# A change to a kernel

A Trainium2 kernel in raw Bass. Each change is traced through the code before it is run; then its result is given, and at the end why.

## The inputs

From the reference program:

~~~python
kernel_name = 'mk_conv_preact_d1_conv_nhwc768_r2_8650c2'
_drawn_inputs = setup_inputs
def setup_inputs(seed: int=0):
    np.random.seed(seed)
    _w = jnp.asarray
    def _rec_inputs():
        import jax
        import jax.numpy as jnp
        _gk = jax.random.key(seed)
        x = -0.0002221 + 1 * jax.random.normal(jax.random.fold_in(_gk, 1), (8, 32, 32, 384), jnp.float32)
        return x
    x = _rec_inputs()
    def _L0_conv_setup():
        import jax, jax.numpy as jnp
        import numpy as np
        DIM = 384
        NUM_BLOCKS = 4
        BLOCK = DIM // NUM_BLOCKS
        SCALE = 0.02
        def _block_mul(t, w):
            return jnp.einsum('...bd,bdk->...bk', t, w)
        key = jax.random.key(seed)
        ks = jax.random.split(key, 7)
        x = jax.random.normal(ks[0], (8, 32, 32, DIM), dtype=jnp.float32)
        w1 = SCALE * jax.random.normal(ks[1], (2, NUM_BLOCKS, BLOCK, BLOCK), dtype=jnp.float32)
        b1 = SCALE * jax.random.normal(ks[2], (2, NUM_BLOCKS, BLOCK), dtype=jnp.float32)
        w2 = SCALE * jax.random.normal(ks[3], (2, NUM_BLOCKS, BLOCK, BLOCK), dtype=jnp.float32)
        b2 = SCALE * jax.random.normal(ks[4], (2, NUM_BLOCKS, BLOCK), dtype=jnp.float32)
        lim = 1.0 / np.sqrt(DIM)
        bias_w = jax.random.uniform(ks[5], (DIM, DIM), minval=-lim, maxval=lim, dtype=jnp.float32)
        bias_b = jax.random.uniform(ks[6], (DIM,), minval=-lim, maxval=lim, dtype=jnp.float32)
        return {'x': x, 'w1': w1, 'b1': b1, 'w2': w2, 'b2': b2, 'bias_w': bias_w, 'bias_b': bias_b}
    _L0_conv_all = _L0_conv_setup()
    _L0_conv_in = {k: v for k, v in _L0_conv_all.items() if k in ('w1', 'b1', 'w2', 'b2', 'bias_w', 'bias_b')}
    del _L0_conv_all
    return {'x': x, 'L0_conv_w1': _L0_conv_in['w1'], 'L0_conv_b1': _L0_conv_in['b1'], 'L0_conv_w2': _L0_conv_in['w2'], 'L0_conv_b2': _L0_conv_in['b2'], 'L0_conv_bias_w': _L0_conv_in['bias_w'], 'L0_conv_bias_b': _L0_conv_in['bias_b']}
def setup_inputs(seed=0):
    import zlib
    import numpy as np
    out = dict(_drawn_inputs(seed))
    spreads = {}
    factors = {'L0_conv_b1': 8.0}
    for name, (base, spread) in spreads.items():
        noise = np.random.default_rng([zlib.crc32(name.encode()), seed]).standard_normal(out[name].shape)
        drawn = base * np.exp(spread * noise) if base else spread * noise
        out[name] = jnp.asarray(drawn.astype(out[name].dtype))
    for name, factor in factors.items():
        out[name] = (out[name] * factor).astype(out[name].dtype)
    return out
~~~

## The kernel

This version passes the check below. Parts that the changes do not touch are left out, as marked.

~~~python
import numpy as np
import concourse.bass as bass
from concourse import mybir
from contextlib import ExitStack
BATCHES, SIDE, CH = 8, 32, 384
# ... lines 6 to 12 stand in the diff
def fourier_tables():
    w = np.arange(SIDE)
    width = np.zeros((2, 4, SIDE, 2, 2, 2, 16))
    for kind in range(2):
        for j in range(2):
            first = kind == 0 and j == 0
            for kw in range(17):
                c = np.cos(2 * np.pi * kw * w / SIDE) / ROOT
                s = -np.sin(2 * np.pi * kw * w / SIDE) / ROOT
                t = width[kind, 2 * j:2 * j + 2]
                half = np.sqrt(0.5)
                if kw in (0, 16):
                    x = kw // 16
                    if first:
# ... lines 27 to 51 left out
    rows = height.reshape(SIDE, TILES, 2, 2)
# ... lines 53 to 74 left out
    back = width.copy()
    back[..., 0:15] *= 2
    width = width.reshape(2, 128, 2, 64)
    back = back.reshape(2, 128, 2, 64)
    inv = np.zeros((3, 128, 128))
    for n, (kind, odd) in enumerate(((0, 0), (1, 0), (1, 1))):
        r, i = back[kind, :, 0].T, back[kind, :, 1].T
        inv[n] = np.concatenate([i, r] if odd else [r, i])
    const = np.zeros((2, TILES, 2, 2))
    for t in range(TILES):
        got = width[0 if t == 0 else 1].sum(0).reshape(2, 2, 2, 16)[..., 15]
        const[:, t] = np.where(np.abs(got) < 1e-9, 0, got)
# ... lines 87 to 102 stand in the diff
Z_EVAC = 2.0 ** -7
H_EVAC = 1 / H_SCALE
# ... lines 105 to 111 stand in the diff
    TAB16[_name] = (TAB16W, TAB16W + _wide)
    TAB16W += _wide
def constants():
    width, hgt, xf, xi, inv, const = fourier_tables()
    own, block3 = group_tables()
    tab = np.zeros((128, TABW))
    tab16 = np.zeros((128, TAB16W))
# ... lines 119 to 121 left out
    put("width", width.reshape(2, 128, 128).transpose(1, 0, 2))
# ... lines 123 to 125 left out
    put("heightT", H_SCALE * np.concatenate([hgt[0].T, hgt[1].T], axis=1))
# ... lines 127 to 147 left out
    return tab, np.stack([high, low], axis=1), marks.astype(np.float16)
def spectral_block_kernel(nc, x, w1, b1, b1h, w2, w2t, b2, bias_wt, bias_b, tab_d, tab16_d, marks_d, out):
# ... lines 150 to 154 left out
    AX = mybir.AxisListType
    ctx = ExitStack()
    with ctx:
        def sb(name, shape, dt=f32):
            return ctx.enter_context(nc.sbuf_tensor(name, shape, dt))
        def sem(name):
# ... lines 161 to 167 stand in the diff
        r = sb("r", [128, 2, 9, CH], f16)
        rho = sb("rho", [128, 2, BLOCKS, 2, 2, 512], f16)
        rhoX = sb("rhoX", [128, 2, BLOCKS, 2, 32], f16)
        g = sb("g", [128, TILES, CH])
        tab = sb("tab", [128, TABW])
        tab16 = sb("tab16", [128, 2, TAB16W], f16)
        w1R = sb("w1R", [128, 2, BLOCKS, 2, BC], f16)
        w1I = sb("w1I", [128, 2, BLOCKS, 2, BC], f16)
# ... lines 176 to 193 stand in the diff
        peaks1 = sb("peaks1", [128, 2])
        peaks2 = sb("peaks2", [128, 3])
        power = sb("power", [128, 2])
# ... lines 197 to 202 left out
        def view(buf, at, rows, *dims):
            n = int(np.prod(dims))
            names = "abcd"[:len(dims)]
            flat = buf[0:rows, :, :].rearrange("k t c -> k (t c)")[:, at:at + n]
            return flat.rearrange(f"k ({' '.join(names)}) -> k {' '.join(names)}", **dict(zip(names, dims)))
        w1raw = view(o_sb, 0, 128, BLOCKS, 2, BC)
        biasraw = view(o_sb, 768, 128, 3, CH)
        w2raw = view(o_sb, 1920, 128, BLOCKS, 2, BC)
        w2f = view(g, 0, 128, BLOCKS, 4, BC)
        w2T = view(g, 1536, BC, BLOCKS, 2, BC + 3)
        banks = [ctx.enter_context(nc.psum_tensor(f"bank{i}", [128, 512], f32)) for i in range(8)]
# ... lines 214 to 219 stand in the diff
        tables_in = sem("tables_in")
        w1_in = sem("w1_in")
# ... lines 222 to 227 left out
        w1r_ready = sem("w1r_ready")
# ... lines 229 to 240 left out
        y_prod = sem("y_prod")
        y_raw = sem("y_raw")
        y_sq = sem("y_sq")
        mean_prod = sem("mean_prod")
        var_prod = sem("var_prod")
        dve_step = sem("dve_step")
        std_ready = sem("std_ready")
# ... lines 248 to 253 stand in the diff
        spec_prod = sem("spec_prod")
        spec_sum = sem("spec_sum")
# ... lines 256 to 258 left out
        rhoh_ready = sem("rhoh_ready")
        rhol_ready = sem("rhol_ready")
        rhoB_ready = sem("rhoB_ready")
        g_prod = sem("g_prod")
        gr_ready = sem("gr_ready")
        gi_ready = sem("gi_ready")
# ... lines 265 to 271 stand in the diff
            return tab16[0:rows, :, TAB16[name][0]:TAB16[name][1]]
        width = T("width").rearrange("k (a m) -> k a m", a=2)
        height = T("height").rearrange("k s (a m) -> k s a m", a=2)
        heightT = T("heightT").rearrange("k s (a m) -> k s a m", a=2)
# ... lines 276 to 282 stand in the diff
        def w1_loads():
            for q in range(3):
# ... lines 285 to 288 left out
        def b1_loads():
            yield b1s[:, 0:2, :], b1h.rearrange("(o h) n -> o h n", o=1).to_broadcast([128, 2, CH])
            for ri in range(2):
                yield b1s[64 * ri:64 * ri + 64, 2, :], b1[ri].rearrange("(o b) n -> o (b n)", o=1).to_broadcast([64, CH])
# ... lines 293 to 306 left out
        def mark_loads():
            for blk in range(BLOCKS):
# ... lines 309 to 315 stand in the diff
            return rho[0:BC, s, 2 * half:2 * half + 2, :, :, :].rearrange("k b a x m -> k (b a) x m")[:, :, 0, t:512:4]
        def rho_blocks(s, half):
            return rho[0:BC, s, 2 * half:2 * half + 2, :, :, :].rearrange("k b a x (c p) -> k (b a) x c p", p=16)
        def rho_x(s, j, bank):
            bs = slice(2 * (j - 8), 2 * (j - 8) + 2)
            src = bank[0:BC, 0:264].rearrange("k (c m) -> k c m", m=66)
            ab = rho[0:BC, s, bs, :, :, :].rearrange("k b a x m -> k (b a x m)")[:, 15:4096:16].rearrange("k (c m) -> k c m", m=64)
            return ab, rhoX[0:BC, s, bs, :, 15:32:16].rearrange("k b a m -> k (b a) m"), src[:, :, 0:64], src[:, :, 64:66]
# ... lines 324 to 329 left out
        def _(sp):
            def load(b, p):
                for h in range(2):
                    sp.dma_start(x_sb[p][:, 4 * h:4 * h + 4, :].rearrange("p t c -> p (t c)"),
                                 x[b, :, h * 4 * CH:(h + 1) * 4 * CH]).then_inc(x_loaded[p][h], 16)
            sp.dma_start(tab[:, 0:WIDTH_COLS], tab_d[:, 0:WIDTH_COLS]).then_inc(width_in, 16)
            load(0, 0)
            sp.dma_start(b1small[:, :], b1.rearrange("a b n -> (a b) n")).then_inc(w1_in, 16)
            sp.wait_ge(w1_zeroed, 1)
            for dst, src in w1_loads():
                sp.dma_start(dst, src).then_inc(w1_in, 16)
            sp.dma_start(tab[:, WIDTH_COLS:TABW], tab_d[:, WIDTH_COLS:TABW]).then_inc(consts_in, 16)
            sp.wait_ge(zeroed, N_ZERO)
            with nc.allow_non_contiguous_dma(reason="one column of 96 per block"):
                for dst, src in w2_loads():
                    sp.dma_start(dst, src).then_inc(w2_in, 16)
            for dst, src in bias_loads():
                sp.dma_start(dst, src).then_inc(bias_in, 16)
            sp.dma_start(tab16[:, :, :], tab16_d).then_inc(tables_in, 16)
            for dst, src in b1_loads():
                sp.dma_start(dst, src).then_inc(b1_in, 16)
            load(1, 1)
            for dst, src in mark_loads():
                sp.dma_start(dst, src).then_inc(marks_in, 16)
            def store(b):
                for h in range(2):
# ... lines 356 to 365 stand in the diff
                sp.wait_ge(stored[h], 16 * BATCHES + 16)
        @block.tensor
        def _(pe):
            def mm(o, lhsT, rhs, start, stop, **kw):
# ... lines 370 to 412 stand in the diff
                        pe.wait_ge(zh_ready, 9 * b + u - 2)
                        pe.wait_ge(zl_ready, 9 * b + u - 2)
                    bank = b_bank[u % 3]
                    if u < 8:
                        t, half = u // 2, u % 2
                        for k in range(2):
                            blk = 2 * half + k
                            K = 128 if blk < 3 else BC
                            o = bank[:, 192 * k:192 * k + 192]
                            for part, w in ((0, w1R), (1, w1I)):
                                S = [y[p][0:K, s, blk, part, t:512:4] for s in range(2)]
                                W = [w[0:K, s, blk, :, :].rearrange("k a n -> k (a n)") for s in range(2)]
                                last = mm3(o, S, W, part == 0, part == 1)
                    else:
                        for part in range(2):
                            for blk in range(BLOCKS):
                                K = 128 if blk < 3 else BC
                                S = [y[p][0:K, s, blk, :, :].rearrange("k a n -> k (a n)")[:, 15:1024:16] for s in range(2)]
                                W = [w1R[0:K, s, blk, part, :] for s in range(2)]
                                last = mm3(bank[64 * part:64 * part + 64, 96 * blk:96 * blk + 96], S, W, True, True)
                    last.then_inc(z_prod, 1)
            def p3(b, u, first):
                if first and u == 0:
                    pe.wait_ge(tables_in, 16)
                    pe.wait_ge(w2_forms, 2)
                if u == 0:
                    pe.wait_ge(gr_ready, 8 * b + 8)
                elif u == 1:
                    pe.wait_ge(gi_ready, 8 * b + 8)
                elif u == 2:
                    pe.wait_ge(gi_ready, 8 * b + 6)
                else:
                    pe.wait_ge(spec_sum, 9 * b + u - 2)
                pe.wait_ge(zh_ready, 9 * b + u + 1)
                pe.wait_ge(zl_ready, 9 * b + u + 1)
                rows = 96 if u in (6, 7) else 128
# ... lines 449 to 466 stand in the diff
                            last = mm3(bank[0:BC, 128 * c:128 * c + 128], [r[0:K, s, j, BC * c:BC * c + BC] for s in range(2)],
                                       [heightT[0:K, s, j // 6, :] for s in range(2)], True, True)
                    else:
                        for c in range(2):
                            blk = 2 * (j - 8) + c
                            last = mm3(bank[0:BC, 132 * c:132 * c + 132], [r[:, s, 8, BC * blk:BC * blk + BC] for s in range(2)],
                                       [xi[:, s, :] for s in range(2)], True, True)
                    last.then_inc(rho_prod, 1)
            def c2_bias(b, p, gi, first):
                if first and gi == 0:
# ... lines 477 to 480 left out
                elif gi % 2:
                    pe.wait_ge(gr_ready, 8 * b + 8 + (gi - 3) + 2)
# ... lines 483 to 487 left out
            def c2_rho(b, gi, first):
# ... lines 489 to 492 left out
                bank = c_bank[gi % 3]
                for blk in range(BLOCKS):
                    parts = [(bank[:, BC * blk:BC * blk + BC], rho[:, :, blk, ri, part, 128 * q:128 * q + 128], ri, 2 * part + ri) for ri in range(2)]
                    if gi == 1:
                        parts += [(bank[0:32, BC * blk:BC * blk + BC], rhoX[:, :, blk, ri, :], ri, ri) for ri in range(2)]
                    for o, S, ri, w in parts:
                        K = BC + 3 if ri == 0 else BC
                        mm(o, S[0:K, 0], w2s[0:K, 0, blk, w, :], False, False, skip_group_check=True)
                        mm(o, S[0:K, 0], w2s[0:K, 1, blk, w, :], False, False, skip_group_check=True)
                        last = mm(o, S[0:BC, 1], w2s[0:BC, 0, blk, w, :], False, blk == BLOCKS - 1 and o is parts[-1][0], skip_group_check=True)
                last.then_inc(g_prod, 1)
            def p6(b):
                for t in range(TILES):
                    if t >= 3:
                        pe.wait_ge(o_ready, 8 * b + 8 + t - 2)
                    pe.wait_ge(gr_ready, 8 * b + 8 + 2 * (t // 2) + 2)
                    pe.wait_ge(gi_ready, 8 * b + 8 + 2 * (t // 2) + 2)
                    mm(b_bank[t % 3][:, 0:CH], inv[:, 0 if t == 0 else 1 + t % 2, :], g[:, t, :], True, True).then_inc(o_prod, 1)
            def image(b, p, more=True, first=False):
# ... lines 512 to 523 stand in the diff
                pe.wait_ge(rhol_ready, 10 * b + 10)
                for gi in range(8):
                    if gi >= 3:
                        c2_bias(b, p, gi, first)
                    if gi == 1:
                        pe.wait_ge(rhoB_ready, 4 * b + 4)
                    c2_rho(b, gi, first)
                    if gi == 1 and more:
                        mean(b + 1)
                    if gi == 3 and more:
# ... lines 534 to 540 stand in the diff
                for blk in range(BLOCKS):
                    M = BC + 3 if k == 0 else BC
                    last = mm(c_bank[k][0:M, 96 * blk:96 * blk + 96], w2T[:, blk, k, 0:M], w2raw[0:BC, blk, 1, :], True, True)
                last.then_inc(w2_prod, 1)
# ... lines 545 to 547 left out
            image(0, 0, first=True)
            with pe.Fori(1, BATCHES - 2, 2) as b:
                for p in range(2):
                    image(b + p, 1 - p)
            image(BATCHES - 1, 1, more=False)
        @block.gpsimd
        def _(pool):
# ... lines 555 to 559 left out
            def all_peak(own, over_all):
                nc.gpsimd.partition_all_reduce(over_all, own, 128, bass.bass_isa.ReduceOp.max).then_inc(peak_reduced, 1)
            pool.wait_ge(peak_ready, 1)
            all_peak(extreme[:, 0:2], peaks1[:, :])
# ... lines 564 to 567 left out
            do(nc.gpsimd.tensor_scalar(w2f[0:BC, :, 1, :], w2raw[0:BC, :, 1, :], -1.0, None, ALU.mult))
            do(nc.gpsimd.tensor_scalar(w2f[BC:BC + 3, :, 0, :], w2raw[BC:BC + 3, :, 0, :], rowscale[BC:BC + 3, :], None, ALU.mult))
            pool.wait_ge(second_largest, 2)
            do(nc.gpsimd.tensor_copy(extreme[BC:BC + 3, 4:5], extreme[BC:BC + 3, 2:3]))
            do(nc.gpsimd.memset(extreme[BC:BC + 3, 2:3], 0.0))
            pool.wait_ge(s1_ready, 1)
            do(nc.gpsimd.tensor_tensor(extreme[:, 2:5], extreme[:, 2:5], coef[:, 2:5], ALU.mult))
            do(nc.gpsimd.tensor_scalar(extreme[:, 3:5], extreme[:, 3:5], s1[:, :], None, ALU.mult))
            all_peak(extreme[:, 2:5], peaks2[:, :])
        @block.scalar
# ... lines 578 to 599 stand in the diff
                bank = c_bank[(2 * q) % 3]
                nc.scalar.activation(g[0:64, 2 * q, :], bank[0:64, 0:CH], ACT.Copy, scale=unscale[0:64, :]).then_inc(gr_ready, 1)
                nc.scalar.activation(g[64:128, 2 * q + 1, :], bank[64:128, 0:CH], ACT.Copy, scale=unscale[64:128, :]).then_inc(gr_ready, 1)
            def r_high(b, u):
                rows = 96 if u in (6, 7) else 128
                act.wait_ge(spec_sum, 9 * b + u + 1)
                nc.scalar.activation(r[0:rows, 0, u, :], rsum[0:rows, u, :], ACT.Relu).then_inc(rh_ready, 1)
            def weight_high(dst, src, scale, ready):
                nc.scalar.activation(dst[0], src, ACT.Copy, scale=scale).then_inc(ready, 1)
            def copy_b(b):
                act.wait_ge(rhoh_ready, 10 * b + 8)
                for half in range(2):
                    v = rho_blocks(0, half)
                    nc.scalar.activation(v[:, :, 1, :, 0:15], v[:, :, 0, :, 0:15], ACT.Copy).then_inc(rhoB_ready, 1)
            def image(b, p, more=True, first=False):
                for u in range(9):
                    act.wait_ge(z_prod, 9 * b + u + 1)
# ... lines 617 to 623 stand in the diff
                        act.wait_ge(s2_ready, 1)
                        weight_high(*bias_parts, bias_ready)
                    if first and m == 4:
# ... lines 627 to 633 stand in the diff
                    if j < 8:
                        nc.scalar.activation(rho_ab(0, j), bank[0:BC, :].rearrange("k (c m) -> k c m", m=128), ACT.Copy, scale=H_EVAC).then_inc(rhoh_ready, 1)
                    else:
                        xab, xc, src_ab, src_c = rho_x(0, j, bank)
                        nc.scalar.activation(xc, src_c, ACT.Copy, scale=H_EVAC)
                        nc.scalar.activation(xab, src_ab, ACT.Copy, scale=H_EVAC).then_inc(rhoh_ready, 1)
                copy_b(b)
                if more:
                    square(b + 1, 0)
                    square(b + 1, 1)
# ... lines 644 to 650 stand in the diff
                    y_high(b + 1, 1 - p, 0)
                    y_high(b + 1, 1 - p, 1)
# ... lines 653 to 674 stand in the diff
                for p in range(2):
                    image(b + p, 1 - p)
            image(BATCHES - 1, 1, more=False)
        @block.vector
        def _(dve):
            def stat(b, k):
                dve.wait_ge(dve_step, NSTEP * b + k)
            def step(ins):
# ... lines 683 to 739 stand in the diff
            def spectrum_sum(b, u):
                rows = 96 if u in (6, 7) else 128
                dve.wait_ge(spec_prod, 9 * b + u + 1)
                nc.vector.scalar_tensor_tensor(out=rsum[0:rows, u, :], in0=c_bank[u % 3][0:rows, 0:CH], scalar=H_EVAC,
                                               in1=b1s[0:rows, 2 if u == 8 else u % 2, :], op0=ALU.mult, op1=ALU.add).then_inc(spec_sum, 1)
            def r_low(b, u):
                rows = 96 if u in (6, 7) else 128
                dve.wait_ge(spec_sum, 9 * b + u + 1)
                dve.wait_ge(rh_ready, 9 * b + u + 1)
                nc.vector.scalar_tensor_tensor(out=r[0:rows, 1, u, :], in0=rsum[0:rows, u, :], scalar=0.0, in1=r[0:rows, 0, u, :],
                                               op0=ALU.max, op1=ALU.subtract).then_inc(rl_ready, 1)
            def g_imag(b, q):
                dve.wait_ge(g_prod, 8 * b + 2 * q + 2)
                bank = c_bank[(2 * q + 1) % 3]
                nc.vector.tensor_scalar(g[64:128, 2 * q, :], bank[0:64, 0:CH], unscale[0:64, :], None, ALU.mult).then_inc(gi_ready, 1)
                nc.vector.tensor_scalar(g[0:64, 2 * q + 1, :], bank[64:128, 0:CH], unscale[64:128, :], None, ALU.mult).then_inc(gi_ready, 1)
            def image(b, p, more=True, first=False):
                for u in range(9):
# ... lines 758 to 781 stand in the diff
                        if j == 8:
                            dve.wait_ge(rhol_ready, 10 * b + 8)
                        xab, xc, src_ab, src_c = rho_x(1, j, bank)
                        hab, hc, _, _ = rho_x(0, j, bank)
                        low(xc, src_c, H_EVAC, hc)
                        low(xab, src_ab, H_EVAC, hab).then_inc(rhol_ready, 1)
# ... lines 788 to 790 left out
                if more:
                    channel_means(b + 1)
                g_imag(b, 0)
                if more:
                    moments(b + 1)
                g_imag(b, 1)
                if more:
                    scales(b + 1)
                    y_low(b + 1, 1 - p, 0)
                    y_low(b + 1, 1 - p, 1)
# ... lines 801 to 807 stand in the diff
                    if t % 4 == 0:
                        dve.wait_ge(stored[t // 4], 16 * b + 16)
                    bank = b_bank[t % 3]
                    nc.vector.tensor_tensor(o_sb[:, t, 0:288].rearrange("p (i q) -> p i q", q=3), bank[:, 0:288].rearrange("p (i q) -> p i q", q=3),
                                            x_sb[p][:, t, :].rearrange("p (i q) -> p i q", q=4)[:, :, 0:3], ALU.add)
                    nc.vector.tensor_tensor(o_sb[:, t, 288:384].rearrange("p (i c) -> p i c", c=3), bank[:, 288:384].rearrange("p (i c) -> p i c", c=3),
# ... lines 814 to 820 stand in the diff
            nc.vector.memset(mg[:, :], 0.0).then_inc(stored[0], 16)
            nc.vector.memset(nt[:, :], 0.0).then_inc(stored[1], 16)
# ... lines 823 to 827 left out
            def scale_of(k, peaks, out):
                dve.wait_ge(peak_reduced, k + 1)
                do(nc.vector.tensor_reduce(power[:, k:k + 1], peaks, AX.X, ALU.max))
# ... lines 831 to 835 left out
            def first_scale():
                dve.wait_ge(zeroed, N_ZERO)
# ... lines 838 to 841 left out
                nc.vector.tensor_tensor(extreme[:, 0:2], extreme[:, 0:2], coef[:, 0:2], ALU.mult).then_inc(peak_ready, 1)
                scale_of(0, peaks1[:, :], s1[:, :])
                nc.vector.tensor_copy(nt[:, 1:2], s1[:, :]).then_inc(s1_ready, 1)
# ... lines 845 to 847 left out
            def weight_low(dst, src, scale, ready):
                dve.wait_ge(ready, 1)
                low(dst[1], src, scale, dst[0]).then_inc(ready, 1)
            def second_forms():
# ... lines 852 to 857 left out
                nc.vector.tensor_tensor(w2f[0:BC, :, 3, :], w2raw[0:BC, :, 0, :], v_bank[0:BC], ALU.subtract).then_inc(w2_forms, 1)
                nc.vector.tensor_scalar(w2f[BC:BC + 3, :, 2, :], w2raw[BC:BC + 3, :, 1, :], rowscale[BC:BC + 3, :], None, ALU.mult).then_inc(w2_forms, 1)
            def largest_weight():
                dve.wait_ge(w2_forms, 2)
                nc.vector.tensor_reduce(extreme[0:BC + 3, 2:3], w2f[0:BC + 3, :, :, :], AX.XYZ, ALU.max, apply_absolute_value=True).then_inc(second_largest, 1)
            def largest_bias():
                dve.wait_ge(bias_in, 16 * N_BIAS)
                nc.vector.tensor_reduce(extreme[:, 3:4], biasraw[:, :, :], AX.XY, ALU.max, apply_absolute_value=True).then_inc(second_largest, 1)
            def second_scales():
                scale_of(1, peaks2[:, :], s2[:, :])
                do(nc.vector.scalar_tensor_tensor(out=s12h[:, :], in0=s1[:, :], scalar=0.5, in1=s2[:, :], op0=ALU.mult, op1=ALU.mult))
                do(nc.vector.tensor_scalar(sbias[:, :], s12h[:, :], 1 / Y_SCALE, None, ALU.mult))
                do(nc.vector.tensor_copy(w2scale[:, :], s2[:, :]))
                do(nc.vector.tensor_copy(w2scale[96:128, :], s12h[96:128, :]))
                nc.vector.reciprocal(unscale[:, :], s12h[:, :]).then_inc(s2_ready, 1)
# ... lines 873 to 884 stand in the diff
                    image(b + p, 1 - p)
            image(BATCHES - 1, 1, more=False)
def rows_of_tiles():
    return np.array([[h for q in (2 * t, 2 * t + 1) for h in ((0, SIDE // 2) if q == 0 else (q, SIDE - q))] for t in range(TILES)])
def kernel(x, L0_conv_w1, L0_conv_b1, L0_conv_w2, L0_conv_b2, L0_conv_bias_w, L0_conv_bias_b):
    import concourse.bacc as bacc
    from concourse.bass_utils import run_bass_kernel_spmd
    rows = rows_of_tiles()
    x = np.asarray(x)
    order = np.array([[96 * ct + 3 * i + q if q < 3 else 288 + 3 * i + ct for i in range(32) for q in range(4)] for ct in range(3)]).ravel()
    xt = x[:, rows.T][..., order]
    xt = np.ascontiguousarray(xt.transpose(0, 1, 3, 2, 4)).reshape(BATCHES, 128, TILES * CH)
# ... lines 897 to 916 left out
~~~

## The check

Each version is built for the chip and then run in the instruction-level simulator with its race detector on. The run must end, and the outputs must be finite and agree with the reference within bounds. A version can fail by a data race, a semaphore race, a deadlock, NaN or inf, wrong values, a read of memory that it has not written, or a refusal by the build. The simulator fills memory that was never written with NaN and refuses most reads of bytes that still belong to an earlier tile.

## Change 1, to the kernel above

~~~diff
--- before.py
+++ after.py
@@ -6,7 +6,8 @@
 BLOCKS, BC = 4, 96
 GROUP = 12
 TILES = 8
-KT = 4
+NT = 3
+KT = NT + 1
 PIX = SIDE * SIDE
 GN_EPS = 1e-5
 ROOT = float(np.sqrt(SIDE))
@@ -87,16 +88,13 @@
     return width, hgt.reshape(2, 128, 128), xf.reshape(128, 128), xi.reshape(128, 132), inv, const.reshape(64)
 def group_tables():
     own = np.zeros((128, 128))
-    block3 = np.zeros((BC, 2, 128))
+    block3 = np.zeros((128, 128))
     for a in range(128):
         for b in range(128):
             if a % 4 < 3 and b % 4 < 3 and (a // 4 * 3 + a % 4) // GROUP == (b // 4 * 3 + b % 4) // GROUP:
                 own[a, b] = 1 / GROUP
-    for n in range(BC):
-        for m in range(BC):
-            if n % 32 // 4 == m % 32 // 4:
-                block3[n, 0, 4 * (m % 32) + 3] = 1 / GROUP
-                block3[n, 1, m] = 1 / GROUP
+            if a % 4 == 3 and b % 4 == 3 and a // 16 == b // 16:
+                block3[a, b] = 1 / GROUP
     return own, block3
 Y_SCALE = 64.0
 H_SCALE = 32.0
@@ -105,7 +103,7 @@
 W_TOP = 8.0
 TAB, TAB16 = {}, {}
 TABW = TAB16W = 0
-for _name, _wide in (("width", 256), ("inv", 384), ("own", 128), ("block3", 256), ("const", 64), ("rowscale", 1), ("coef", 5)):
+for _name, _wide in (("width", 256), ("inv", 384), ("own", 128), ("block3", 128), ("const", 64), ("rowscale", 1), ("coef", 5)):
     TAB[_name] = (TABW, TABW + _wide)
     TABW += _wide
 for _name, _wide in (("height", 256), ("xf", 128), ("xi", 132), ("heightT", 256)):
@@ -161,7 +159,7 @@
             return ctx.enter_context(nc.semaphore(name))
         x_sb = [sb(f"x_sb{p}", [128, TILES, CH]) for p in range(2)]
         o_sb = sb("o_sb", [128, TILES, CH])
-        yraw = sb("yraw", [128, KT, 2, 512])
+        yraw = sb("yraw", [128, NT, 2, 512])
         y = [sb(f"y{p}", [128, 2, KT, 2, 512], f16) for p in range(2)]
         z = sb("z", [128, 2, 9, CH], f16)
         rsum = sb("rsum", [128, 9, CH])
@@ -176,18 +174,18 @@
         biasw = sb("biasw", [128, 2, 3, CH], f16)
         w2s = sb("w2s", [128, 2, BLOCKS, 4, BC], f16)
         b1s = sb("b1s", [128, 3, CH])
-        sumsq = sb("sumsq", [128, KT])
-        mc = sb("mc", [128, KT])
-        xs1 = sb("xs1", [128, KT, 64])
-        xs2 = sb("xs2", [128, KT, 64])
-        sX = sb("sX", [128, KT])
-        mg = sb("mg", [128, KT])
-        dev = sb("dev", [128, KT])
-        qv = sb("qv", [128, KT])
-        var = sb("var", [128, KT])
-        std_t = sb("std_t", [128, KT])
-        rstd = sb("rstd", [128, KT])
-        nt = sb("nt", [128, KT])
+        sumsq = sb("sumsq", [128, NT])
+        mc = sb("mc", [128, NT + 1])
+        xs1 = sb("xs1", [128, NT, 64])
+        xs2 = sb("xs2", [128, NT, 64])
+        sX = sb("sX", [128, NT])
+        mg = sb("mg", [128, NT])
+        dev = sb("dev", [128, NT])
+        qv = sb("qv", [128, NT + 1])
+        var = sb("var", [128, NT])
+        std_t = sb("std_t", [128, NT])
+        rstd = sb("rstd", [128, NT])
+        nt = sb("nt", [128, NT])
         junk = sb("junk", [128, 960])
         extreme = sb("extreme", [128, 5])
         b1small = sb("b1small", [2 * BLOCKS, BC])
@@ -214,6 +212,7 @@
         y_bank = banks[0:2]
         b_bank = banks[2:5]
         c_bank = banks[5:8]
+        rho_bank = [*b_bank, y_bank[1]]
         x_loaded = [[sem(f"x_loaded{p}{h}") for h in range(2)] for p in range(2)]
         width_in = sem("width_in")
         consts_in = sem("consts_in")
@@ -248,6 +247,7 @@
         scale_ready = sem("scale_ready")
         yh_ready = sem("yh_ready")
         yl_ready = sem("yl_ready")
+        y3_ready = sem("y3_ready")
         z_prod = sem("z_prod")
         zh_ready = sem("zh_ready")
         zl_ready = sem("zl_ready")
@@ -265,7 +265,9 @@
         o_prod = sem("o_prod")
         o_ready = sem("o_ready")
         stored = [sem(f"stored{h}") for h in range(2)]
-        NSTEP = 20
+        Y_ITEMS = 2 * NT
+        MEANS, MOMENTS, VAR_READ, CENTRED = 4, 14, 15, 22
+        NSTEP = 22
         def T(name, rows=128):
             if name in TAB:
                 return tab[0:rows, TAB[name][0]:TAB[name][1]]
@@ -276,7 +278,7 @@
         xf, xi = T("xf"), T("xi")
         inv = T("inv").rearrange("k (a m) -> k a m", a=3)
         own = T("own")
-        block3 = T("block3", rows=BC).rearrange("k (a m) -> k a m", a=2)
+        block3 = T("block3")
         const = T("const")
         rowscale = T("rowscale")
         coef = T("coef")
@@ -309,7 +311,7 @@
                 yield rho[BC:BC + 3, 0, blk, 0, :, :].rearrange("k a m -> k (a m)"), marks_d[:, 0:1024]
                 yield rhoX[BC:BC + 3, 0, blk, 0, :], marks_d[:, 1024:1056]
         N_W1, N_B1, N_W2, N_BIAS, N_MARK = (len(list(loads())) for loads in (w1_loads, b1_loads, w2_loads, bias_loads, mark_loads))
-        N_ZERO = 7
+        N_ZERO = 6
         WIDTH_COLS = 256
         def rho_ab(s, j):
             t, half = j // 2, j % 2
@@ -356,10 +358,19 @@
                     sp.wait_ge(o_ready, 8 * b + 8 + 4 * h + 4)
                     sp.dma_start(out[b, :, h * 4 * CH:(h + 1) * 4 * CH],
                                  o_sb[:, 4 * h:4 * h + 4, :].rearrange("p t c -> p (t c)")).then_inc(stored[h], 16)
+            def block3_rows(b, p):
+                for c in range(NT):
+                    sp.wait_ge(yh_ready, NT * b + c + 1)
+                    sp.wait_ge(yl_ready, NT * b + c + 1)
+                    sp.dma_start(y[p][32 * c:32 * c + 32, :, NT, :, :].rearrange("k s a n -> k s (a n)"),
+                                 y[p][3:128:4, :, c, :, :].rearrange("k s a n -> k s (a n)")).then_inc(y3_ready, 16)
+            block3_rows(0, 0)
             with sp.Fori(0, BATCHES - 3, 2) as b:
                 for p in range(2):
+                    block3_rows(b + p + 1, 1 - p)
                     store(b + p)
                     load(b + p + 2, p)
+            block3_rows(BATCHES - 1, 1)
             for p in range(2):
                 store(BATCHES - 2 + p)
             for h in range(2):
@@ -370,43 +381,42 @@
                 return nc.tensor.matmul(o, lhsT, rhs, start=start, stop=stop, **kw)
             def p1(b, p, m, first=False):
                 ct, h = m // 2, m % 2
-                rows = 128 if ct < 3 else BC
                 if m >= 2 or not first:
-                    pe.wait_ge(y_raw, 8 * b + m - 1)
+                    pe.wait_ge(y_raw, Y_ITEMS * b + m - 1)
                 if m == 0 and not first:
-                    pe.wait_ge(dve_step, NSTEP * (b - 1) + 13)
+                    pe.wait_ge(dve_step, NSTEP * (b - 1) + VAR_READ)
                 if ct == 0:
                     pe.wait_ge(x_loaded[p][h], (b - p) * 8 + 16)
                 for i in range(4):
                     t = 4 * h + i
-                    src = x_sb[p][:, t, 128 * ct:128 * ct + 128] if ct < 3 else x_sb[p][:, t, 3:CH:4]
-                    last = mm(y_bank[h][0:rows, 128 * i:128 * i + 128], src, width[:, 0 if t == 0 else 1, :], True, True)
+                    src = x_sb[p][:, t, 128 * ct:128 * ct + 128]
+                    last = mm(y_bank[h][:, 128 * i:128 * i + 128], src, width[:, 0 if t == 0 else 1, :], True, True)
                 last.then_inc(y_prod, 1)
             def group_mean(src, at):
-                mm(y_bank[0][:, at + 3:at + 4], block3[:, 1, :], src[0:BC, 3:4], True, True)
-                mm(y_bank[0][:, at:at + 3], own, src[:, 0:3], True, False)
-                return mm(y_bank[0][:, at:at + 3], block3[:, 0, :], src[0:BC, 3:4].to_broadcast([BC, 3]), False, True)
+                mm(y_bank[0][:, at:at + NT], own, src[:, 0:NT], True, False)
+                return mm(y_bank[0][:, at:at + NT], block3, src[:, NT:NT + 1].to_broadcast([128, NT]), False, True)
             def mean(b):
-                pe.wait_ge(y_raw, 8 * b + 8)
-                pe.wait_ge(dve_step, NSTEP * b + 3)
+                pe.wait_ge(y_raw, Y_ITEMS * (b + 1))
+                pe.wait_ge(dve_step, NSTEP * b + MEANS)
                 group_mean(mc, 0).then_inc(mean_prod, 1)
             def variance(b):
-                pe.wait_ge(dve_step, NSTEP * b + 12)
+                pe.wait_ge(dve_step, NSTEP * b + MOMENTS)
                 group_mean(qv, 8).then_inc(var_prod, 1)
             def mm3(o, S, W, start, stop, **kw):
                 mm(o, S[0], W[0], start, False, **kw)
                 mm(o, S[0], W[1], False, False, **kw)
                 return mm(o, S[1], W[0], False, stop, **kw)
             def c1(b, p, first):
-                pe.wait_ge(yh_ready, 4 * b + 2)
-                pe.wait_ge(yl_ready, 4 * b + 2)
+                pe.wait_ge(yh_ready, NT * b + 2)
+                pe.wait_ge(yl_ready, NT * b + 2)
                 if first:
                     pe.wait_ge(w1r_ready, 2)
                     pe.wait_ge(w1i_ready, 4)
                 for u in range(9):
                     if u == 1:
-                        pe.wait_ge(yh_ready, 4 * b + 4)
-                        pe.wait_ge(yl_ready, 4 * b + 4)
+                        pe.wait_ge(yh_ready, NT * b + 3)
+                        pe.wait_ge(yl_ready, NT * b + 3)
+                        pe.wait_ge(y3_ready, 16 * NT * (b + 1))
                     if u < 3:
                         pe.wait_ge(o_ready, 8 * b + (7, 8, 6)[u])
                     else:
@@ -449,18 +459,21 @@
                 table = xf if u == 8 else height[:, :, u // 6, :]
                 mm3(c_bank[u % 3][0:rows, 0:CH], [table[:, s, 0:rows] for s in range(2)],
                     [z[:, s, u, :] for s in range(2)], True, True).then_inc(spec_prod, 1)
-            def p4(b):
+            def p4(b, more):
                 for j in range(10):
-                    if j < 3:
+                    if j == 3:
+                        if more:
+                            pe.wait_ge(y_raw, Y_ITEMS * (b + 2))
+                    elif j < 3:
                         pe.wait_ge(zh_ready, 9 * b + 7 + j)
                         pe.wait_ge(zl_ready, 9 * b + 7 + j)
                     else:
-                        pe.wait_ge(rhoh_ready, 10 * b + j - 2)
-                        pe.wait_ge(rhol_ready, 10 * b + j - 2)
+                        pe.wait_ge(rhoh_ready, 10 * b + j - 3)
+                        pe.wait_ge(rhol_ready, 10 * b + j - 3)
                     if j < 9:
                         pe.wait_ge(rh_ready, 9 * b + j + 1)
                         pe.wait_ge(rl_ready, 9 * b + j + 1)
-                    bank = b_bank[j % 3]
+                    bank = rho_bank[j % 4]
                     if j < 8:
                         K = 96 if j >= 6 else 128
                         for c in range(4):
@@ -512,12 +525,11 @@
                 c1(b, p, first)
                 p3(b, 0, first)
                 p3(b, 1, first)
-                for m in range(8):
-                    if more:
+                for m in range(7):
+                    if more and m < Y_ITEMS:
                         p1(b + 1, 1 - p, m)
-                    if m < 7:
-                        p3(b, m + 2, first)
-                p4(b)
+                    p3(b, m + 2, first)
+                p4(b, more)
                 for gi in range(3):
                     c2_bias(b, p, gi, first)
                 pe.wait_ge(rhoh_ready, 10 * b + 10)
@@ -534,7 +546,7 @@
                         variance(b + 1)
                 p6(b)
             pe.wait_ge(width_in, 16)
-            for m in range(8):
+            for m in range(Y_ITEMS):
                 p1(0, 0, m, first=True)
             pe.wait_ge(w2_in, 16 * N_W2)
             for k in range(2):
@@ -578,22 +590,21 @@
         def _(act):
             def y_copy(b, m):
                 ct, h = m // 2, m % 2
-                rows = 128 if ct < 3 else BC
-                act.wait_ge(y_prod, 8 * b + m + 1)
-                nc.scalar.activation(yraw[0:rows, ct, :, 256 * h:256 * h + 256].rearrange("k a (t m) -> k t a m", t=4),
-                                     y_bank[h][0:rows, :].rearrange("k (t a m) -> k t a m", t=4, a=2), ACT.Copy).then_inc(y_raw, 1)
+                act.wait_ge(y_prod, Y_ITEMS * b + m + 1)
+                nc.scalar.activation(yraw[:, ct, :, 256 * h:256 * h + 256].rearrange("k a (t m) -> k t a m", t=4),
+                                     y_bank[h][:, :].rearrange("k (t a m) -> k t a m", t=4, a=2), ACT.Copy).then_inc(y_raw, 1)
             def square(b, ct):
-                act.wait_ge(y_raw, 8 * b + 2 * ct + 2)
+                act.wait_ge(y_raw, Y_ITEMS * b + 2 * ct + 2)
                 if ct:
-                    act.wait_ge(y_sq, 4 * b + ct)
+                    act.wait_ge(y_sq, NT * b + ct)
                 nc.scalar.activation(junk[:, :].rearrange("k (a m) -> k a m", m=15),
                                      yraw[:, ct, :, :].rearrange("k a (c m) -> k (a c) m", m=16)[:, :, 0:15],
                                      ACT.Square, accum_out=sumsq[:, ct:ct + 1]).then_inc(y_sq, 1)
             def std(b):
-                act.wait_ge(dve_step, NSTEP * b + 13)
+                act.wait_ge(dve_step, NSTEP * b + VAR_READ)
                 nc.scalar.activation(std_t[:, :], var[:, :], ACT.Sqrt).then_inc(std_ready, 1)
             def y_high(b, p, ct):
-                act.wait_ge(dve_step, NSTEP * b + 20)
+                act.wait_ge(dve_step, NSTEP * b + CENTRED)
                 nc.scalar.activation(y[p][:, 0, ct, :, :], yraw[:, ct, :, :], ACT.Copy, scale=rstd[:, ct:ct + 1]).then_inc(yh_ready, 1)
             def g_real(b, q):
                 act.wait_ge(g_prod, 8 * b + 2 * q + 1)
@@ -617,7 +628,7 @@
                     nc.scalar.activation(z[:, 0, u, :], b_bank[u % 3][:, 0:CH], ACT.Copy, scale=Z_EVAC).then_inc(zh_ready, 1)
                 r_high(b, 0)
                 for m in range(8):
-                    if more:
+                    if more and m < Y_ITEMS:
                         y_copy(b + 1, m)
                     r_high(b, m + 1)
                     if first and m == 1:
@@ -627,7 +638,7 @@
                         weight_high(*w2_parts, w2_ready)
                 for j in range(10):
                     act.wait_ge(rho_prod, 10 * b + j + 1)
-                    bank = b_bank[j % 3]
+                    bank = rho_bank[j % 4]
                     if j == 8:
                         act.wait_ge(rhoh_ready, 10 * b + 8)
                         act.wait_ge(rhol_ready, 10 * b + 8)
@@ -644,7 +655,6 @@
                 g_real(b, 0)
                 if more:
                     square(b + 1, 2)
-                    square(b + 1, 3)
                 g_real(b, 1)
                 if more:
                     std(b + 1)
@@ -653,22 +663,21 @@
                 g_real(b, 2)
                 if more:
                     y_high(b + 1, 1 - p, 2)
-                    y_high(b + 1, 1 - p, 3)
                 g_real(b, 3)
             act.wait_ge(zeroed, N_ZERO)
-            nc.scalar.activation(std_t[:, :], sumsq[:, :], ACT.Copy).then_inc(gr_ready, 8)
-            for m in range(8):
+            nc.scalar.activation(std_t[:, :], sumsq[:, :], ACT.Sqrt).then_inc(gr_ready, 8)
+            for m in range(Y_ITEMS):
                 y_copy(0, m)
-            for ct in range(KT):
+            for ct in range(NT):
                 square(0, ct)
+            std(0)
             act.wait_ge(s1_ready, 1)
             weight_high(*w1_parts, w1r_ready)
             act.wait_ge(w1r_ready, 2)
             for s in range(2):
                 nc.scalar.activation(w1I[:, s, :, 1, :], w1R[:, s, :, 0, :], ACT.Copy).then_inc(w1i_ready, 1)
                 nc.scalar.activation(w1I[:, s, :, 0, :], w1R[:, s, :, 1, :], ACT.Copy, scale=-1.0).then_inc(w1i_ready, 1)
-            std(0)
-            for ct in range(KT):
+            for ct in range(NT):
                 y_high(0, 0, ct)
             image(0, 0, first=True)
             with act.Fori(1, BATCHES - 2, 2) as b:
@@ -683,57 +692,60 @@
                 ins.then_inc(dve_step, 1)
             def xcols():
                 return yraw[:, :, :, :].rearrange("k c a m -> k c (a m)")[:, :, 15:1024:16]
-            constb = const.rearrange("k (o m) -> k o m", o=1).to_broadcast([128, KT, 64])
+            constb = const.rearrange("k (o m) -> k o m", o=1).to_broadcast([128, NT, 64])
             def bc(a):
-                return a[:, :].rearrange("k (c o) -> k c o", o=1).to_broadcast([128, KT, 64])
+                return a[:, 0:NT].rearrange("k (c o) -> k c o", o=1).to_broadcast([128, NT, 64])
             def low(out, value, factor, high):
                 return nc.vector.scalar_tensor_tensor(out=out, in0=value, scalar=factor, in1=high, op0=ALU.mult, op1=ALU.subtract)
             def channel_means(b):
-                dve.wait_ge(y_raw, 8 * b + 8)
+                dve.wait_ge(y_raw, Y_ITEMS * (b + 1))
                 step(nc.vector.tensor_tensor(xs1[:, :, :], xcols(), constb, ALU.mult))
                 stat(b, 1)
-                step(nc.vector.tensor_reduce(mc[:, :], xs1[:, :, :], AX.X, ALU.add))
+                step(nc.vector.tensor_reduce(mc[:, 0:NT], xs1[:, :, :], AX.X, ALU.add))
                 stat(b, 2)
-                step(nc.vector.tensor_scalar(mc[:, :], mc[:, :], 1.0 / PIX, None, ALU.mult))
+                step(nc.vector.tensor_scalar(mc[:, 0:NT], mc[:, 0:NT], 1.0 / PIX, None, ALU.mult))
                 stat(b, 3)
+                step(nc.vector.tensor_reduce(mc[:, NT:NT + 1], mc[:, 0:NT], AX.X, ALU.add))
                 step(nc.vector.tensor_tensor(xs1[:, :, :], bc(mc), constb, ALU.mult))
-                stat(b, 4)
+                stat(b, 5)
                 step(nc.vector.tensor_tensor(xs1[:, :, :], xcols(), xs1[:, :, :], ALU.subtract))
-                stat(b, 5)
+                stat(b, 6)
                 step(nc.vector.tensor_tensor(xs2[:, :, :], xs1[:, :, :], xs1[:, :, :], ALU.mult))
-                stat(b, 6)
+                stat(b, 7)
                 step(nc.vector.tensor_reduce(sX[:, :], xs2[:, :, :], AX.X, ALU.add))
             def moments(b):
-                stat(b, 7)
-                dve.wait_ge(y_sq, 4 * b + 4)
+                stat(b, 8)
+                dve.wait_ge(y_sq, NT * (b + 1))
                 step(nc.vector.scalar_tensor_tensor(out=sX[:, :], in0=sumsq[:, :], scalar=2.0, in1=sX[:, :], op0=ALU.mult, op1=ALU.add))
                 dve.wait_ge(mean_prod, b + 1)
-                step(nc.vector.tensor_copy(mg[:, :], y_bank[0][:, 0:4]))
-                stat(b, 9)
-                step(nc.vector.tensor_tensor(dev[:, :], mc[:, :], mg[:, :], ALU.subtract))
+                step(nc.vector.tensor_copy(mg[:, :], y_bank[0][:, 0:NT]))
                 stat(b, 10)
+                step(nc.vector.tensor_tensor(dev[:, :], mc[:, 0:NT], mg[:, :], ALU.subtract))
+                stat(b, 11)
                 step(nc.vector.tensor_tensor(dev[:, :], dev[:, :], dev[:, :], ALU.mult))
-                stat(b, 11)
-                step(nc.vector.scalar_tensor_tensor(out=qv[:, :], in0=sX[:, :], scalar=1.0 / PIX, in1=dev[:, :], op0=ALU.mult, op1=ALU.add))
+                stat(b, 12)
+                step(nc.vector.scalar_tensor_tensor(out=qv[:, 0:NT], in0=sX[:, :], scalar=1.0 / PIX, in1=dev[:, :], op0=ALU.mult, op1=ALU.add))
+                stat(b, 13)
+                step(nc.vector.tensor_reduce(qv[:, NT:NT + 1], qv[:, 0:NT], AX.X, ALU.add))
             def scales(b):
                 dve.wait_ge(var_prod, b + 1)
-                step(nc.vector.tensor_scalar(var[:, :], y_bank[0][:, 8:12], GN_EPS, None, ALU.add))
+                step(nc.vector.tensor_scalar(var[:, :], y_bank[0][:, 8:8 + NT], GN_EPS, None, ALU.add))
                 dve.wait_ge(std_ready, b + 1)
                 step(nc.vector.reciprocal(rstd[:, :], std_t[:, :]))
-                stat(b, 14)
+                stat(b, 16)
                 step(nc.vector.tensor_tensor(nt[:, :], rstd[:, :], rstd[:, :], ALU.mult))
-                stat(b, 15)
+                stat(b, 17)
                 step(nc.vector.tensor_tensor(nt[:, :], nt[:, :], var[:, :], ALU.mult))
-                stat(b, 16)
+                stat(b, 18)
                 step(nc.vector.tensor_scalar(nt[:, :], nt[:, :], -0.5, 1.5, ALU.mult, ALU.add))
-                stat(b, 17)
+                stat(b, 19)
                 step(nc.vector.scalar_tensor_tensor(out=rstd[:, :], in0=rstd[:, :], scalar=Y_SCALE, in1=nt[:, :], op0=ALU.mult, op1=ALU.mult))
                 step(nc.vector.tensor_tensor(xs1[:, :, :], bc(mg), constb, ALU.mult))
-                stat(b, 19)
+                stat(b, 21)
                 step(nc.vector.tensor_tensor(xcols(), xcols(), xs1[:, :, :], ALU.subtract))
             def y_low(b, p, ct):
-                dve.wait_ge(dve_step, NSTEP * b + 20)
-                dve.wait_ge(yh_ready, 4 * b + ct + 1)
+                dve.wait_ge(dve_step, NSTEP * b + CENTRED)
+                dve.wait_ge(yh_ready, NT * b + ct + 1)
                 flat = "k a m -> k (a m)"
                 low(y[p][:, 1, ct, :, :].rearrange(flat), yraw[:, ct, :, :].rearrange(flat), rstd[:, ct:ct + 1],
                     y[p][:, 0, ct, :, :].rearrange(flat)).then_inc(yl_ready, 1)
@@ -758,24 +770,25 @@
                     dve.wait_ge(z_prod, 9 * b + u + 1)
                     dve.wait_ge(zh_ready, 9 * b + u + 1)
                     low(z[:, 1, u, :], b_bank[u % 3][:, 0:CH], Z_EVAC, z[:, 0, u, :]).then_inc(zl_ready, 1)
-                    if first and u == 4:
-                        largest_bias()
+                    if first and u == 1:
+                        largest_weight()
+                    if first and u == 5:
+                        second_scales()
                 if first:
-                    second_scales()
                     scale_b1()
                 spectrum_sum(b, 0)
                 for u in range(1, 9):
                     spectrum_sum(b, u)
                     r_low(b, u - 1)
-                    if first and u == 4:
+                    if first and u == 3:
                         weight_low(*bias_parts, bias_ready)
-                    if first and u == 7:
+                    if first and u == 6:
                         weight_low(*w2_parts, w2_ready)
                 r_low(b, 8)
                 for j in range(10):
                     dve.wait_ge(rho_prod, 10 * b + j + 1)
                     dve.wait_ge(rhoh_ready, 10 * b + j + 1)
-                    bank = b_bank[j % 3]
+                    bank = rho_bank[j % 4]
                     if j < 8:
                         low(rho_ab(1, j), bank[0:BC, :].rearrange("k (c m) -> k c m", m=128), H_EVAC, rho_ab(0, j)).then_inc(rhol_ready, 1)
                     else:
@@ -801,7 +814,6 @@
                 g_imag(b, 2)
                 if more:
                     y_low(b + 1, 1 - p, 2)
-                    y_low(b + 1, 1 - p, 3)
                 g_imag(b, 3)
                 for t in range(TILES):
                     dve.wait_ge(o_prod, 8 * b + t + 1)
@@ -814,7 +826,7 @@
                                             x_sb[p][:, t, 3:CH:4].rearrange("p (c i) -> p i c", c=3), ALU.add).then_inc(o_ready, 1)
             nc.vector.memset(w1raw[:, :, :, :], 0.0).then_inc(w1_zeroed, 1)
             for a in (w2T[:, :, 0, BC:BC + 3], w2raw[96:99, :, :, :], w2f[96:99, :, :, :], rhoX[0:BC, :, :, :, :],
-                      yraw[96:128, 3, :, :], extreme[:, :], sumsq[:, :]):
+                      extreme[:, :], sumsq[:, :]):
                 nc.vector.memset(a, 0.0).then_inc(zeroed, 1)
             nc.vector.memset(qv[:, :], 0.0).then_inc(o_ready, 8)
             nc.vector.memset(dev[:, :], 0.0).then_inc(gi_ready, 8)
@@ -873,12 +885,12 @@
             first_scale()
             channel_means(0)
             moments(0)
+            largest_bias()
             weight_low(*w1_parts, w1r_ready)
             scales(0)
-            for ct in range(KT):
+            for ct in range(NT):
                 y_low(0, 0, ct)
             second_forms()
-            largest_weight()
             image(0, 0, first=True)
             with dve.Fori(1, BATCHES - 2, 2) as b:
                 for p in range(2):
~~~

### Trace

1. The hunks in order.
 - Constants: `NT = 3`, `KT = NT + 1`.
 - `group_tables`: `block3` becomes one 128x128 matrix, so its `tab` slice is 128 columns, not 256.
 - `yraw` and the statistics buffers shrink to NT columns, with `mc` and `qv` at NT + 1. `y` keeps KT.
 - `rho_bank` is the three `b_bank` banks plus `y_bank[1]`.
 - New semaphore `y3_ready`. Step constants are 4, 14, 15, 22; `NSTEP` is 22; `N_ZERO` is 6.
 - SP: `block3_rows` DMAs fill tile NT of `y`.
 - PE: `p1` runs six items, `group_mean` uses two matmuls, `c1` waits on `y3_ready`, and `p4` rotates four banks.
 - ACT: six copies, three squares, and `std(0)` moved ahead of the w1 weight work. The first dummy activation uses Sqrt.
 - DVE: renumbered steps. `largest_bias` and `largest_weight` move, as do `second_scales` and the low weight parts. The `yraw` memset goes.

2. Group matrices. Column 4i+3 of tile ct holds channel 288+3i+ct (from `order`), whose group is 24 + i//4, where i//4 is a//16. `block3` links rows with a%4 == 3 and equal a//16, applied to `src[:, NT:NT + 1]`, the sum over three tiles. That is 4 rows x 3 tiles = 12 channels at weight 1/12. `own` is zero on those rows. The sums agree with the old grouping.

3. Step numbers. `channel_means` issues eight steps: product, reduce, scale, total of `mc` (4), broadcast product (5), subtract, square, reduce (8). `moments` issues 9 to 14, the last being `qv[:, NT:NT + 1]`. `scales` issues `var` as 15, `rstd` 16, `nt` 17 to 19, `rstd` 20, `xs1` 21, centred columns 22. So MEANS 4, MOMENTS 14, VAR_READ 15 and CENTRED 22 match. `stat(b, 5)` covers both 4 and 5.

4. `block3_rows`. Does the row map keep the old order? Partition 32c+i receives source partition 4i+3 of tile c, channel 288+3i+c, the same as the old `x_sb[..., 3:CH:4]`. Both sides have 32 partitions, 2 by 1024 f16, with partitions only in dim 0. The `c1` K for block 3 is 96, and 3 x 32 = 96 rows are written. Each DMA waits `yh_ready` and `yl_ready` at 3b+c+1, and `c1` waits the full `16 * NT * (b + 1)`: 48 for image 0, 96 for image 1, 384 for image 7. The Trainium skill's DMA page says only a full count shows that data landed. Could image b+1's increments fill image b's count? Those DMAs need `y_high(b + 1)`, hence `variance(b + 1)`, which PE issues after `c1(b)`. That closes it.

5. SP order. Images 1 to 6 are copied in the loop (b = 0, 2, 4), 7 after it, with buffers 1, 0, ..., 1. `block3_rows(1, 1)` precedes `store(0)`. `y_high(1)` on ACT is issued in image 0 and does not wait for store 0, so no cycle comes from here.

6. Startup on ACT, in the new order: `y_copy(0, 0..5)`, `square(0, 0..2)`, `std(0)`, then `act.wait_ge(s1_ready, 1)` and `weight_high(*w1_parts, w1r_ready)`. `std(0)` begins with `act.wait_ge(dve_step, NSTEP * b + VAR_READ)`, that is 15. Which DVE instruction brings the fifteenth increment? By step 3 it is the `var` step at the head of `scales(0)`.

7. Startup on DVE: `first_scale()`, `channel_means(0)`, `moments(0)`, `largest_bias()`, `weight_low(*w1_parts, w1r_ready)`, `scales(0)`. Before `weight_low`, `dve_step` stands at 8 + 6 = 14. `weight_low` starts with `dve.wait_ge(ready, 1)`, here `w1r_ready >= 1`.

8. Who raises `w1r_ready` first? In the printed code, `weight_high` raises it by 1 on ACT, and `weight_low` raises it by 1 after its own wait. `act.wait_ge(w1r_ready, 2)` and the PE's `pe.wait_ge(w1r_ready, 2)` fit exactly these two. So DVE needs ACT's `weight_high`.

9. The queues compared. ACT sits at `std(0)` with `dve_step` at 14, wanting 15. DVE sits in `weight_low` with `w1r_ready` at 0, wanting 1. The ScalarE and VectorE queues are strict FIFO, as the PSUM page of the Trainium skill says, so neither can pass its waiting instruction. In the old order `std(0)` stood after `weight_high` and the two `w1I` pairs, so ACT raised `w1r_ready` before it waited for step 13. The move of `std(0)` removes that.

10. Could something else give the fifteenth step? The helper `step` does `ins.then_inc(dve_step, 1)` and is used in the three statistics functions. The body of `do` is in left-out lines. If it added to `dve_step`, the exact counts of step 3 and the waits `NSTEP * b + k` would no longer name their instructions, so it cannot be a contributor in a working numbering. PE only waits on that semaphore.

11. Do the two engines reach those points? `mean(0)` on PE needs `y_raw` 6 and `dve_step` 4, and `moments(0)` then gets `mean_prod`. `variance(0)` needs 14, and the matmul into columns 8 to 10 proceeds. `largest_bias` waits on `bias_in`, loaded by SP after `zeroed` reaches 6, with six memsets (five in the loop's remaining tuple entries plus `sumsq`): w2T, w2raw, w2f, rhoX, `extreme`, `sumsq`. That count holds, so the tuple is six in all. Nothing stops DVE sooner in the printed lines.

12. Remaining places. `p4` with four banks waits at j = 4 for `rhoh_ready` 10b+1, the release of bank 0 by j = 0. At j = 3 it uses `y_bank[1]`, free after `y_raw` 6(b+2). `mean` uses bank 0 only. The next `p1` with m = 1 follows `rho` readers through later waits on `rhoh_ready` and `rhol_ready` of 10b+10. These look ordered, and none is reached.

13. Weighing. The startup cycle is fixed by program order and holds on every schedule, before image 0's first convolution. No data error behind it can show, since nothing after it runs. The forecast is that ACT and DVE wait on each other for ever in the prologue.

Verdict before the run: it deadlocks (chance of passing: 3 in 100).

### Result

The version deadlocked.

~~~text
DeadlockException: Deadlock detected!
simulate(): machine quiescent with 28 timeline(s) still parked — deadlock:
  core 0 I-282: parked on SemWait { wait: SyncWait { sync_type: semaphore, id: 135, ant_name: Some("yh_ready"), wait_mode: sem_ge_imm, wait_value: Some(2), wait_reg: None }, receive_overhead_ns: 12 }
  core 0 I-3284: parked on SemWait { wait: SyncWait { sync_type: semaphore, id: 122, ant_name: Some("second_largest"), wait_mode: sem_ge_imm, wait_value: Some(2), wait_reg: None }, receive_overhead_ns: 35 }
  core 0 I-3319: parked on SemWait { wait: SyncWait { sync_type: semaphore, id: 132, ant_name: Some("dve_step"), wait_mode: sem_ge_imm, wait_value: Some(15), wait_reg: None }, receive_overhead_ns: 8 }
[cut]
~~~

## Trying a fix

Step 9 found this: the message shows ACT's `std(0)` at `dve_step` 15. Pool's `second_largest` 2 and the PE's `yh_ready` 2 are consequences; DVE's line is cut. Moving `scales(0)` ahead of `weight_low` supplies step 15 and keeps the early `std(0)`.

~~~diff
--- before.py
+++ after.py
@@ -887,6 +887,6 @@
             moments(0)
             largest_bias()
+            scales(0)
             weight_low(*w1_parts, w1r_ready)
-            scales(0)
             for ct in range(NT):
                 y_low(0, 0, ct)
~~~

DVE now issues step 15 without `w1r_ready`. ACT finishes `std(0)` and raises `w1r_ready`; DVE completes step 22, then `weight_low`, which raises the count to 2 before ACT's `y_high`. PE parked at `yh_ready` 2 has already issued `variance(0)`, so `var_prod` is available. No count changes. The remaining risk is a fault hidden behind the prologue, in `block3_rows` or the four-bank `p4`, and the left-out `w1_parts`; the printed orders look sound. Chance of passing: 85 in 100.

The patched version passed the check.

The pass confirms that issuing `scales(0)` before `weight_low` removes the startup cycle; the patched version was not run on a chip. The patch cures it and keeps the early `std(0)`. It gives up w1's low half being made before `scales(0)`; ACT's `w1I` copies wait for that half. Putting `std(0)` after ACT's `weight_high(*w1_parts, w1r_ready)` is another place. The forecast that `variance(0)` was already issued rested on left-out PE lines.

## Why change 1 failed

The deciding rule is program order in the code plus the strict FIFO queues of ScalarE and VectorE stated by the PSUM page of the Trainium skill. Before the change, `std(0)` stood after `weight_high` and the `w1I` copies, so `w1r_ready` rose before ACT waited for a step of `scales(0)`. A chip would hang too.

The trace in hindsight. The forecast of a deadlock was right, and steps 6 to 9 decided it. Step 10 rested on the left-out body of `do`, and its argument was an inference; the message, parked on `dve_step`, settles that nothing else had supplied the missing count. Step 11 left open the PE prologue lines for `mean(0)` and `variance(0)`; the pass shows that PE serves both without `w1r_ready` having risen. The grouping, `block3_rows` and four-bank checks of steps 2, 4 and 12 concern lines that the patched version keeps, so its pass supports them; the failing version never reached image 0's convolution.

To carry over. When a call that waits on another engine is moved earlier in its queue, list every increment that it now precedes and check whether the awaited step depends on one of them, directly or through another engine.
